# A change to a kernel

A Trainium2 kernel in raw Bass. Each change is traced through the code before it is run; then its result is given, and at the end why.

## The inputs

From the reference program:

~~~python
kernel_name = 'mk_decoder_postln_d2_seqx_r4_80c7e3'
~~~

The reference program's inputs, by name, type and shape:

~~~text
x: float32 [8, 256, 256]
ctx_1024: float32 [8, 120, 256]
L0_attn_kernel: float32 [3, 16, 256, 64]
L0_attn_WO: float32 [1, 1024, 256]
L0_xattn_Wq: float32 [256, 256]
L0_xattn_bq: float32 [256]
L0_xattn_Wk: float32 [256, 256]
L0_xattn_bk: float32 [256]
L0_xattn_Wv: float32 [256, 256]
L0_xattn_bv: float32 [256]
L0_xattn_Wo: float32 [256, 256]
L0_xattn_bo: float32 [256]
L0_ffn_w_gate: float32 [1024, 256]
L0_ffn_w_up: float32 [1024, 256]
L0_ffn_w_down: float32 [256, 1024]
L1_attn_ln1_g: float32 [256]
L1_attn_ln1_b: float32 [256]
L1_attn_ln2_g: float32 [256]
L1_attn_ln2_b: float32 [256]
L1_attn_Wq: float32 [256, 256]
L1_attn_bq: float32 [256]
L1_attn_Wk: float32 [256, 256]
L1_attn_bk: float32 [256]
L1_attn_Wv: float32 [256, 256]
L1_attn_bv: float32 [256]
L1_attn_Wi: float32 [256, 1]
L1_attn_bi: float32 [1]
L1_attn_Wf: float32 [256, 1]
L1_attn_bf: float32 [1]
L1_attn_Wo: float32 [256, 256]
L1_attn_bo: float32 [256]
L1_attn_W1: float32 [256, 768]
L1_attn_b1: float32 [768]
L1_attn_W2: float32 [768, 256]
L1_attn_b2: float32 [256]
L1_xattn_Wq: float32 [256, 256]
L1_xattn_bq: float32 [256]
L1_xattn_Wk1: float32 [256, 256]
L1_xattn_bk1: float32 [256]
L1_xattn_Wk2: float32 [256, 256]
L1_xattn_bk2: float32 [256]
L1_xattn_Wv1: float32 [256, 256]
L1_xattn_bv1: float32 [256]
L1_xattn_Wv2: float32 [256, 256]
L1_xattn_bv2: float32 [256]
L1_xattn_Wo: float32 [256, 256]
L1_xattn_bo: float32 [256]
L1_xattn_g0: float32 [256]
L1_xattn_beta0: float32 [256]
L1_xattn_g1: float32 [256]
L1_xattn_beta1: float32 [256]
L1_ffn_cn_w1: float32 [256, 256]
L1_ffn_cn_b1: float32 [256]
L1_ffn_cn_w2: float32 [256, 128]
L1_ffn_cn_b2: float32 [128]
L1_ffn_cn_w3: float32 [128, 64]
L1_ffn_cn_b3: float32 [64]
L1_ffn_cn_w4: float32 [64, 1]
L1_ffn_cn_b4: float32 [1]
L1_ffn_gc_w1: float32 [256, 128]
L1_ffn_gc_b1: float32 [128]
L1_ffn_gc_w2: float32 [128, 64]
L1_ffn_gc_b2: float32 [64]
L1_ffn_gc_w3: float32 [64, 1]
L1_ffn_gc_b3: float32 [1]
L1_ffn_adaptive_range: float32 [1]
~~~

## The kernel

This version passes the check below. Parts that the changes do not touch are left out, as marked.

~~~python
from contextlib import ExitStack
import concourse.bass as bass
from concourse import mybir
ALU = mybir.AluOpType
ACT = mybir.ActivationFunctionType
AX = mybir.AxisListType
F32 = mybir.dt.float32
BF16 = mybir.dt.bfloat16
P = 128
EPS = 1e-5
MAGIC = 12582912.0
COL_NAMES = ["L0_xattn_bq", "L0_xattn_bk", "L1_attn_ln1_g", "L1_attn_ln1_b", "L1_attn_ln2_g",
             "L1_attn_ln2_b", "L1_attn_b1", "L1_xattn_bq", "L1_xattn_bk1", "L1_xattn_bk2",
             "L1_xattn_g0", "L1_xattn_beta0", "L1_ffn_cn_b1", "L1_ffn_cn_b2", "L1_ffn_gc_b1"]
ROW_NAMES = ["L0_xattn_bv", "L0_xattn_bo", "L1_attn_bv", "L1_attn_bo", "L1_attn_b2",
# ... lines 16 to 18 left out
class Signal:
    def __init__(self, sem, per, before=0, stride=1):
        self.sem, self.per, self.before, self.stride = sem, per, before, stride
    def at(self, it, k):
        return it * self.per + self.before + self.stride * (k - 1) + 1
# ... lines 24 to 32 stand in the diff
    NB = 2
    NI = B // NB
    T = NB * S // P
    TS = S // P
# ... lines 37 to 43 stand in the diff
    G3 = I["L1_ffn_cn_w3"].shape[1]
    CYCLES = 3
    STEPS = (((0, 0),), ((1, 0), (0, 1)), ((1, 1), (0, 2)), ((1, 2),))
    NC = NB * M
    W0 = 1.0 / (DH0 * DH0 * H)
    with ExitStack() as es:
        def sb(name, shape, dt=F32):
            return es.enter_context(nc.sbuf_tensor(name, shape, dt))
        def signal(name, per=1):
            return Signal(es.enter_context(nc.semaphore(name)), per)
        def signals(name, steps, each=1):
            sem = es.enter_context(nc.semaphore(name))
            return {n: Signal(sem, each * len(steps), each * i) for i, n in enumerate(steps)}
# ... lines 57 to 59 left out
        PS = es.enter_context(nc.psum_tensor("PS", [P, 8, 512], F32))
        def bank(n):
            return PS[:, n, :]
        def bank16(n):
            return PS[:, n, :].bitcast(BF16)
# ... lines 65 to 67 left out
        SCORE_1 = (3, 4, 5, 6)
        MLP_OUT = (2, 1)
# ... lines 70 to 76 stand in the diff
        ident16 = sb("ident16", [P, P], BF16)
        upto = sb("upto", [P, S])
# ... lines 79 to 88 left out
        def view(room, first, parts, shape, dt=F32):
            n = 1
            for d in shape:
                n *= d
            words = n if dt == F32 else n // 2
            flat = room[0:parts, first:first + words]
            flat = flat if dt == F32 else flat.bitcast(dt)
            names = ["abcde"[i] for i in range(len(shape))]
            return flat.rearrange("p (%s) -> p %s" % (" ".join(names), " ".join(names)),
                                  **dict(zip(names[1:], shape[1:])))
# ... lines 99 to 102 left out
        xw_names = ["Wq", "Wk", "Wv", "Wo"]
        x0w = {n: sb("x0T" + n, [P, KD, D]) for n in xw_names}
        wg16 = sb("wg16", [P, KD, F0], BF16)
        wu16 = sb("wu16", [P, KD, F0], BF16)
        wd16 = sb("wd16", [P, C0, D], BF16)
        late = sb("late", [P, 8192])
# ... lines 109 to 120 left out
        cols = sb("cols", [P, I["cols"].shape[1]])
# ... lines 122 to 128 left out
        rows = sb("rows", [P, len(ROW_NAMES), D])
# ... lines 130 to 135 left out
        reach7 = sb("reach7", [P, 1])
        w_mean = sb("w_mean", [P, 3])
# ... lines 138 to 144 stand in the diff
        xs["m"] = xs["z0"] = xs["z1"] = xs["1"]
        xs["4"] = xs["2"]
        xs["3"], xs["h"], xs["5"] = (view(r, 0, P, [T, D]) for r in (x3_room, xh_room, x5_room))
# ... lines 148 to 154 stand in the diff
        v0 = view(work, V, P, [T, H * DH0])
        q0 = view(work, Q, P, [J, N])
        k0 = view(work, K, P, [J, NB, S])
        e0 = view(work, E, P, [2, TS, 2, S])
        e0t = view(work, E + 2048, P, [2, 2, TS, S])
# ... lines 160 to 163 left out
        ctxt = sb("ctxt", [P, KD, NC])
# ... lines 165 to 170 left out
        ex = view(work, K + 1024, P, [2, HC, M])
        maxx = sb("maxx", [P, 2, HC])
        ext = view(work, K + 2944, M, [2, HC, S])
# ... lines 174 to 181 left out
        minus_magic = sb("minus_magic", [P, 1])
# ... lines 183 to 242 left out
        gsum = sb("gsum", [P, KD, NB])
        gh1 = sb("gh1", [P, NB])
# ... lines 245 to 255 stand in the diff
        filled = signal("filled")
# ... lines 257 to 275 stand in the diff
        TAIL = {"z0": (10, 2), "z1": (11, 3), "5": (13, 2)}
        EARLY = {"1": (0, 1), "2": (2, 1), "3": (4, 1), "m": (6, 1), "4": (8, 1)}
# ... lines 278 to 284 left out
        q0_done, q0_kept = signal("q0_done", J), signal("q0_kept", J)
        k0_done, k0_kept = signal("k0_done", J), signal("k0_kept", J)
# ... lines 287 to 297 stand in the diff
        v1_done, v1_kept = signal("v1_done", 2), signal("v1_kept", 2)
        UX = NB * KD * TS
        qx_done, qx_kept = signal("qx_done", NB), signal("qx_kept", NB)
        sx_done, mx_done, dx_done, px_done = (signal(n, UX) for n in ("sx_done", "mx_done", "dx_done", "px_done"))
        tx_done, tx_kept = signal("tx_done", UX), signal("tx_kept", UX)
# ... lines 303 to 328 left out
        GX = NB * KD
# ... lines 330 to 332 left out
        o1_kept = signal("o1_kept", GX)
# ... lines 334 to 349 left out
        coef_kept, coef_crossed, coef_ready, x5_scaled = signal_rounds("coef_steps", ("kept", "crossed", "ready", "x5 scaled"), NB)
# ... lines 351 to 354 left out
        N_CONST = 13
        N_ZEROED = 1
# ... lines 357 to 384 stand in the diff
                                 I["L0_attn_kernel"][n, :, k * P:(k + 1) * P, :].rearrange("h p d -> p h d")
                                 ).then_inc(got["v0" if n == 2 else "qk0"].sem, 16)
            load_ctx(sp, 0)
            load_x(sp, 0)
            wo = I["L0_attn_WO"][0].rearrange("(d j e) m -> e d j m", j=J, e=2)
# ... lines 390 to 401 stand in the diff
                sp.dma_start(m_w[n][:, :, :], by_tile(I["L1_attn_" + n], KD)).then_inc(got["attn1"].sem, 16)
            sp.dma_start(w1[:, :, :], by_tile(I["L1_attn_W1"], KD)).then_inc(got["attn1"].sem, 16)
            sp.dma_start(w2[:, :, :], by_tile(I["L1_attn_W2"], C1)).then_inc(got["attn1"].sem, 16)
            for e, n in enumerate(("Wf", "Wi")):
                for k in range(KD):
                    sp.dma_start(wfi[:, k, e:e + 1], I["L1_attn_" + n][k * P:(k + 1) * P, :]).then_inc(got["attn1"].sem, 16)
            for n in ("Wq", "Wo"):
                sp.dma_start(c_w[n][:, :, :], by_tile(I["L1_xattn_" + n], KD)).then_inc(got["x1"].sem, 16)
            for t, n, k in ((n_w1, "cn_w1", KD), (n_w2, "cn_w2", KD), (g_w1, "gc_w1", KD)):
                sp.dma_start(t[:, :, :], by_tile(I["L1_ffn_" + n], k)).then_inc(got["ffn1"].sem, 16)
# ... lines 412 to 422 stand in the diff
        @blk.tensor
        def _(pe):
            def turn(it, name, src, b):
                for c in range(KD):
                    for ts in range(TS):
                        mm = pe.transpose(bank(TURN_BANK[name][b])[:, c * S + ts * P:c * S + (ts + 1) * P],
                                          src[:, TS * b + ts, c * P:(c + 1) * P], ident[:, :])
                mm.then_inc(turned[name].sem, 1)
            def turn_normed(it, name, src, b):
                pe.wait_ge(normed[{"x1": "1", "x4": "4"}.get(name, name)].sem, normed[{"x1": "1", "x4": "4"}.get(name, name)].at(it, b + 1))
# ... lines 433 to 446 left out
            def project_rows(it, lhs, weight, kc, width, t, n):
                for k in range(kc):
# ... lines 449 to 488 stand in the diff
                    mm = pe.matmul(bank(VALUE_FILL[n]), turned_x[:, k, t * P:(t + 1) * P],
                                   wv0[:, k, h * 512:(h + 1) * 512], start=(k == 0), stop=(k == KD - 1))
# ... lines 491 to 500 left out
            def keys0(it, j):
                if j == 0:
                    pe.wait_ge(q0_kept.sem, q0_kept.at(it, J))
                elif j == 4:
                    pe.wait_ge(p1_done.sem, p1_done.at(it - 1, GX * HC))
# ... lines 506 to 509 left out
                else:
                    pe.wait_ge(k0_kept.sem, k0_kept.at(it, min(j, 4)))
                for k in range(KD):
                    mm = pe.matmul(bank(KEY_FILL[j]), wk0[:, k, j * P:(j + 1) * P], turned_x[:, k, :],
                                   start=(k == 0), stop=(k == KD - 1))
                mm.then_inc(k0_done.sem, 1)
            def project_first():
# ... lines 517 to 523 stand in the diff
                    for k in range(KD):
                        mm = pe.matmul(bank(7 - n % 2), turned_x[:, k, t * P:(t + 1) * P],
                                       wv0[:, k, h * 512:(h + 1) * 512], start=(k == 0), stop=(k == KD - 1))
                    mm.then_inc(v0_done.sem, 1)
                pe.wait_ge(got["qk0"].sem, 16 * 2 * KD)
                for j in range(J):
                    if j < 2:
                        pe.wait_ge(v0_kept.sem, 2 * T - 1 + j)
                    else:
                        pe.wait_ge(q0_kept.sem, j - 1)
                    for k in range(KD):
                        mm = pe.matmul(bank(7 - j % 2), wq0[:, k, j * P:(j + 1) * P], turned_x[:, k, :],
                                       start=(k == 0), stop=(k == KD - 1))
                    mm.then_inc(q0_done.sem, 1)
                for j in range(J):
                    if j < 2:
                        pe.wait_ge(q0_kept.sem, J - 1 + j)
                    else:
                        pe.wait_ge(k0_kept.sem, j - 1)
                    for k in range(KD):
                        mm = pe.matmul(bank(7 - j % 2), wk0[:, k, j * P:(j + 1) * P], turned_x[:, k, :],
                                       start=(k == 0), stop=(k == KD - 1))
                    mm.then_inc(k0_done.sem, 1)
            def scores0(it, u, last=None):
                j, b = u // NB, u % NB
                if u == 0:
                    pe.wait_ge(q0_kept.sem, q0_kept.at(it, J))
                    pe.wait_ge(k0_kept.sem, k0_kept.at(it, J - 2))
# ... lines 552 to 556 left out
                if u == NB * (J - 2):
                    pe.wait_ge(k0_kept.sem, k0_kept.at(it, J))
                for st in range(TS):
                    for hh in range(2):
                        rows = slice(hh * DH0, (hh + 1) * DH0)
                        mm = pe.matmul(bank(2 * (u % 2) + hh)[:, st * S:(st + 1) * S],
                                       q0[rows, j, b * S + st * P:b * S + (st + 1) * P],
                                       k0[rows, j, b, :], start=True, stop=True)
                        if st == TS - 1:
                            mm.then_inc(s0_done.sem, 1)
            def turn0(it, u):
# ... lines 568 to 582 stand in the diff
                    pe.wait_ge(summed["out"].sem, summed["out"].at(last, NB))
                pe.wait_ge(t0_kept_v.sem, t0_kept_v.at(it, u + 1))
                pe.wait_ge(t0_kept_a.sem, t0_kept_a.at(it, u + 1))
# ... lines 586 to 596 left out
            def out0(it, t, lo, hi):
                if t == 0 and lo == 0:
                    if first_pass(it):
                        pe.wait_ge(got["o0"].sem, 16 * 2)
                    pe.wait_ge(p0_done.sem, p0_done.at(it, 2 * (U0 - 1)))
                if t == 0:
                    pe.wait_ge(o0_kept.sem, o0_kept.at(it, hi))
                for j in range(lo, hi):
                    mm = pe.matmul(bank(t // 2)[:, (t % 2) * D:(t % 2 + 1) * D], o0t[:, j, t * P:(t + 1) * P], wo0[:, j, :],
# ... lines 606 to 621 stand in the diff
                        mm = pe.matmul(bank(n)[:, c * NC:(c + 1) * NC], weight[:, k, c * P:(c + 1) * P], src[k],
                                       start=(k == 0), stop=(k == KD - 1))
                mm.then_inc(done.sem, 1)
            def context_token_major(n, weight, src, done):
                for b in range(NB):
                    for k in range(KD):
                        mm = pe.matmul(bank(n)[0:M, b * D:(b + 1) * D], src[k][:, b * M:(b + 1) * M], weight[:, k, :],
# ... lines 629 to 635 stand in the diff
                context_token_major(7, x0w["Wv"], [ctxt[:, k, :] for k in range(KD)], vx_done)
            def context1(it, kv):
                if first_pass(it) and kv == 0:
                    pe.wait_ge(got["ctx"].sem, 16 * 4)
# ... lines 640 to 648 left out
            def queries_x(it, b):
                pe.wait_ge(kept["x1"].sem, kept["x1"].at(it, b + 1))
                project_columns(x0w["Wq"], b, 4 + b, turned_a).then_inc(qx_done.sem, 1)
            def scores_x(it, n):
                b, c, st = n // 4, n // 2 % 2, n % 2
# ... lines 654 to 658 left out
                for g in range(2):
                    rows = slice(64 * g, 64 * (g + 1))
                    mm = pe.matmul(bank(SCORE_X[n % 2] + g)[:, 0:4 * M], qx[rows, c, b * S + st * P:b * S + (st + 1) * P],
                                   kxm[rows, n // 2 % 2, :, :], start=True, stop=True)
                mm.then_inc(sx_done.sem, 1)
            def turn_x(it, n):
                pe.wait_ge(px_done.sem, px_done.at(it, n + 1))
                if n > 0:
                    pe.wait_ge(tx_kept.sem, tx_kept.at(it, n))
# ... lines 668 to 674 stand in the diff
                pe.wait_ge(tx_kept.sem, tx_kept.at(it, 2 * m + 2))
                if m == 0:
                    pe.wait_ge(vx_kept.sem, vx_kept.at(it, 1))
# ... lines 678 to 688 left out
            def out_x(it, b):
                pe.wait_ge(ox_kept.sem, ox_kept.at(it, KD * (b + 1)))
                pe.wait_ge(dx_done.sem, dx_done.at(it, UX - 1))
                project_batch(it, oxt, x0w["Wo"], KD, b, TOKEN_X[b]).then_inc(yx_done.sem, 1)
# ... lines 693 to 699 left out
            def gate(it, t):
# ... lines 701 to 708 left out
            def up(it, t):
# ... lines 710 to 723 left out
            def down(it, t):
# ... lines 725 to 741 left out
                pe.wait_ge(got["x1"].sem, 16 * 2)
# ... lines 743 to 782 left out
            def mlp1(it, u):
                b, c0 = u // (C1 // 2), 2 * (u % (C1 // 2))
# ... lines 785 to 800 left out
                pe.wait_ge(kept["x4"].sem, kept["x4"].at(it, b + 1))
                project_columns(c_w["Wq"], b, QUERY_1[b], turned_a).then_inc(q1_done.sem, 1)
            def scores_1(it, n):
# ... lines 804 to 810 left out
                for kv in range(2):
                    for r in (n % HP, n % HP + 1):
                        rows = slice(32 * r, 32 * (r + 1))
# ... lines 814 to 839 left out
                pe.wait_ge(kept["c0"].sem, kept["c0"].at(it, b + 1))
# ... lines 841 to 862 left out
            def global_net_1(it, b, then):
                pe.wait_ge(kept["c0"].sem, kept["c0"].at(it, b + 1))
                if then is not None:
                    pe.wait_ge(k0_kept.sem, k0_kept.at(then, 5))
# ... lines 867 to 899 left out
            def turn_final(it, b, then=None):
# ... lines 901 to 903 left out
                if b == 0 and then is not None:
                    pe.wait_ge(k0_kept.sem, k0_kept.at(then, J - 2))
# ... lines 906 to 919 stand in the diff
                        keys0(it, J - 2)
                    if u + 1 < U0:
                        scores0(it, u + 1, last)
                    if last is not None and u == 0:
                        keys0(it, J - 1)
# ... lines 925 to 927 left out
                    if u in (U0 - 1, U0 + 1):
# ... lines 929 to 939 stand in the diff
                            pe.wait_ge(w_scaled.sem, 1)
# ... lines 941 to 951 stand in the diff
                turn_normed(it, "x1", xs["1"], 0)
# ... lines 953 to 974 left out
                if then is not None:
# ... lines 976 to 982 stand in the diff
                context1(it, 0)
                gate(it, 1)
# ... lines 985 to 987 left out
                up(it, 1)
# ... lines 989 to 1059 left out
            def one_pass(it, last=None, then=None):
# ... lines 1061 to 1063 left out
                if first_pass(it):
                    fold_norms()
                    pe.wait_ge(folded.sem, len(FOLDED))
                    pe.wait_ge(got["ffn1"].sem, 16 * 7)
                    pe.wait_ge(small_ready.sem, N_SMALL)
# ... lines 1069 to 1079 stand in the diff
                one_pass(it, last=it - 1, then=it + 1)
            one_pass(NI - 1, last=NI - 2)
            turn_final(NI - 1, 1)
        @blk.scalar
        def _(act):
            def keep(it, name, b, scale=None, bias=None):
                n = TURN_BANK[name][b]
                act.wait_ge(turned[name].sem, turned[name].at(it, b + 1))
# ... lines 1088 to 1093 left out
                op.then_inc(kept[name].sem, 1)
            def keep_queries(it, b, n, dst, bias, done, signal_kept):
                act.wait_ge(done.sem, done.at(it, b + 1))
                for c in range(KD):
# ... lines 1098 to 1114 stand in the diff
            def keep_q0(it, j):
                act.wait_ge(q0_done.sem, q0_done.at(it, j + 1))
                act.mul(q0[:, j, :], bank(7), W0).then_inc(q0_kept.sem, 1)
            def keep_k0(it, j):
                act.wait_ge(k0_done.sem, k0_done.at(it, j + 1))
                act.copy(k0[:, j, :, :].rearrange("p b s -> p (b s)"), bank(KEY_FILL[j])).then_inc(k0_kept.sem, 1)
            def keep_first():
                for n in range(2 * T):
                    act.wait_ge(v0_done.sem, n + 1)
                    act.copy(v0[:, n // 2, n % 2 * 512:(n % 2 + 1) * 512], bank(7 - n % 2)).then_inc(v0_kept.sem, 1)
# ... lines 1125 to 1127 left out
                for j in range(J):
                    act.wait_ge(k0_done.sem, j + 1)
                    act.copy(k0[:, j, :, :].rearrange("p b s -> p (b s)"), bank(7 - j % 2)).then_inc(k0_kept.sem, 1)
            def exp0(it, u):
# ... lines 1132 to 1145 stand in the diff
            def load_table(function):
                act.activation(table_probe[:, 0:1], minus_magic[:, 0:1], function, scale=0.0)
            def attn0(it, last=None):
                load_table(ACT.Exp)
                for u in range(U0 + 2):
                    if u < U0:
                        exp0(it, u)
                    if last is not None and u < 2:
                        keep_k0(it, J - 2 + u)
                    if u >= 2 and u % 2 == 1:
# ... lines 1156 to 1168 stand in the diff
                    act.activation(ex[:, n % 2, :, :], ex[:, n % 2, :, :], ACT.Exp).then_inc(px_done.sem, 1)
                keep(it, "x1", 0)
# ... lines 1171 to 1178 left out
                for n in range(UX):
                    if n + 1 < UX:
                        exp_x(n + 1)
                    m = n // 2
# ... lines 1183 to 1190 stand in the diff
                if then is not None:
                    keep_v0(then, 6)
                    keep_v0(then, 7)
            def ffn0(it, then=None):
# ... lines 1195 to 1199 left out
                def keep_hidden(t):
                    act.wait_ge(hq_turned.sem, hq_turned.at(it, t + 1))
                    act.copy(hqt[:, t % 2, :, :].rearrange("p c s -> p (c s)"), bank16(2)).then_inc(hq_kept.sem, 1)
# ... lines 1203 to 1246 left out
            def attn1(it, then=None):
# ... lines 1248 to 1269 left out
                def square(u):
                    b, c0 = u // (C1 // 2), 2 * (u % (C1 // 2))
# ... lines 1272 to 1274 left out
                for u in range(C1):
                    c0 = 2 * (u % (C1 // 2))
# ... lines 1277 to 1319 left out
            def coupled_ffn(it, then=None):
                def keep_c0(b):
                    n = TURN_BANK["c0"][b]
                    act.wait_ge(turned["c0"].sem, turned["c0"].at(it, b + 1))
# ... lines 1324 to 1326 left out
                    op.then_inc(kept["c0"].sem, 1)
                def gelu_1(r, b):
# ... lines 1329 to 1332 left out
                    for c in range(KD):
                        src = bank(HIDDEN[b])[:, c * S:(c + 1) * S] if r == 0 else z_now[:, b, c, :]
# ... lines 1335 to 1378 left out
            act.dma_start(cols[:, :], I["cols"]).then_inc(got["cols"].sem, 16)
            act.dma_start(n_b3[:, :], I["L1_ffn_cn_b3"].rearrange("(p c) -> p c", c=1)).then_inc(got["cols"].sem, 16)
            act.dma_start(g_b2[:, :], I["L1_ffn_gc_b2"].rearrange("(p c) -> p c", c=1)).then_inc(got["cols"].sem, 16)
            act.dma_start(rows[:, :, :], I["rows"].partition_broadcast(P)).then_inc(got["rows"].sem, 16)
            act.dma_start(scalars[:, :], I["scalars"].partition_broadcast(P)).then_inc(got["rows"].sem, 16)
            def one_pass(it, last=None, then=None):
# ... lines 1385 to 1387 left out
                if first_pass(it):
                    act.wait_ge(small_ready.sem, N_SMALL)
                attn1(it, then)
                cross1(it, then)
# ... lines 1392 to 1397 stand in the diff
            one_pass(NI - 1, last=NI - 2)
        @blk.vector
        def _(dve):
            def norm_stats(it, name, src, b):
                for t in range(TS * b, TS * b + TS):
                    op = dve.bn_stats(stat[:, t, :], src(t))
# ... lines 1404 to 1434 left out
            def sum_weight(i, n):
                if i == 0:
                    dve.wait_ge(got["ffn0"].sem, 16 * 3)
                dve.tensor_reduce(w_sum[:, i:i + 1], wn[n][:, :, :], AX.XY, ALU.add, apply_absolute_value=True
                                  ).then_inc(w_summed.sem, 1)
            def scale_weights():
                dve.wait_ge(w_totalled.sem, 1)
                dve.tensor_scalar(w_mean[:, :], bank(7)[:, 0:3], 1.0 / (F0 * D), 1e-5, ALU.mult, ALU.max).then_inc(w_scaled.sem, 1)
                dve.wait_ge(w_scaled.sem, 1)
                dve.reciprocal(w_scale[:, :], w_mean[:, :]).then_inc(w_scaled.sem, 1)
            def round_weight(i, n, step):
                flat = wn[n][:, :, :].rearrange("p a b -> p (a b)")
                if step == 0:
                    dve.wait_ge(w_scaled.sem, 2)
                    dve.tensor_scalar(flat, flat, w_scale[:, i:i + 1], MAGIC, ALU.mult, ALU.add).then_inc(w_rounding.sem, 1)
                elif step == 1:
                    dve.wait_ge(w_rounding.sem, 2 * i + 1)
# ... lines 1452 to 1462 stand in the diff
                    dve.tensor_reduce(nmax0[:, u % 2, hh, :], bank(2 * (u % 2) + hh).rearrange("p (t s) -> p t s", t=TS), AX.X, ALU.max,
                                      negate=True).then_inc(m0_done.sem, 1)
            def inverse0(it, u):
                dve.wait_ge(p0_done.sem, p0_done.at(it, 2 * (u + 1)))
                if u > 1:
# ... lines 1468 to 1475 stand in the diff
                    op = dve.tensor_tensor(v1[:, kv, b, :], bank(MLP_OUT[kv])[0:M, b * D:(b + 1) * D],
                                           row["L1_xattn_bv%d" % (kv + 1)][0:M, :], ALU.add)
                op.then_inc(v1_kept.sem, 1)
            def attn0(it, last=None, then=None):
                for u in range(U0 + 2):
                    if u + 1 < U0:
# ... lines 1482 to 1513 left out
                    if u == 8:
                        dve.wait_ge(vx_done.sem, vx_done.at(it, 1))
                        for b in range(NB):
                            op = dve.tensor_tensor(vxp[:, b, :, ::2, :],
# ... lines 1518 to 1525 stand in the diff
                    dve.wait_ge(y0_done.sem, y0_done.at(it, b + 1))
                    dve.tensor_tensor(pair(res, b), halfbank(0, b), pair(xa, b), ALU.add).then_inc(summed["1"].sem, 1)
# ... lines 1528 to 1853 left out
            def sum_out(it, b):
# ... lines 1855 to 1873 left out
                                                  in1=res[:, t, :], op0=ALU.mult, op1=ALU.add)
# ... lines 1875 to 1882 stand in the diff
            dve.wait_ge(got["rows"].sem, 16 * N_ROWS)
            for dst, src, f in ((half_b4, b4, 0.5), (half_gb3, gb3, 0.5), (reach3, reach, 0.3), (reach7, reach, 0.7)):
                dve.tensor_scalar(dst[:, :], src[:, :], f, None, ALU.mult).then_inc(small_ready.sem, 1)
# ... lines 1886 to 1903 left out
        def _(pool):
# ... lines 1905 to 1913 left out
            def fold_gains():
                pool.wait_ge(turned["x1"].sem, turned["x1"].at(0, NB))
# ... lines 1916 to 1987 left out
                pool.wait_ge(turned["x4"].sem, turned["x4"].at(it, NB))
# ... lines 1989 to 2028 left out
            pool.affine_select(out=upto[:, :], in_=upto[:, :], compare_op=ALU.is_ge, fill=0.0, base=0,
                               pattern=[[1, S]], channel_multiplier=-1).then_inc(const_ready.sem, 1)
            pool.affine_select(out=causal[:, :, :], in_=causal[:, :, :], compare_op=ALU.is_ge, fill=-1e9, base=0,
                               pattern=[[-P, TS], [1, S]], channel_multiplier=-1).then_inc(const_ready.sem, 1)
# ... lines 2033 to 2036 left out
            for m in (head_mask, head_mask16):
                pool.affine_select(out=m[:, :], in_=m[:, :], compare_op=ALU.is_ge, fill=0.0, base=DH - 1,
                                   pattern=[[DH, HC]], channel_multiplier=-1).then_inc(const_ready.sem, 1)
            pool.wait_ge(const_ready.sem, N_CONST - 3)
            for q, m in ((quarter_mask, head_mask), (quarter_mask16, head_mask16)):
                pool.tensor_tensor(q[:, :], m[:, 0:HC // 2], m[:, HC // 2:HC], ALU.add).then_inc(const_ready.sem, 1)
            pool.wait_ge(const_ready.sem, N_CONST - 1)
            pool.tensor_tensor(parity_mask16[:, :], quarter_mask16[:, 0:2], quarter_mask16[:, 2:4], ALU.add
                               ).then_inc(const_ready.sem, 1)
            pool.wait_ge(const_ready.sem, N_CONST)
# ... lines 2047 to 2052 left out
_INS = ["x", "ctx_1024", "L0_attn_kernel", "L0_attn_WO",
# ... lines 2054 to 2064 left out
def kernel(**inputs):
# ... lines 2066 to 2070 left out
    arrays, args = {}, {}
    host = {n: _np.asarray(inputs[n]) for n in _INS}
# ... lines 2073 to 2079 stand in the diff
    shape = inputs["x"].shape
    out = nc.dram_tensor("out_0_dram", shape, _mybir.dt.float32, kind="ExternalOutput").ap()
# ... lines 2082 to 2084 left out
~~~

## The check

Each version is built for the chip and then run in the instruction-level simulator with its race detector on. The run must end, and the outputs must be finite and agree with the reference within bounds. A version can fail by a data race, a semaphore race, a deadlock, NaN or inf, wrong values, a read of memory that it has not written, or a refusal by the build. The simulator fills memory that was never written with NaN and refuses most reads of bytes that still belong to an earlier tile.

## Change 1, to the kernel above

~~~diff
--- before.py
+++ after.py
@@ -24,9 +24,9 @@
 def first_pass(it):
     return isinstance(it, int) and it == 0
 def decoder(nc, I, out):
-    x, ctx_in = I["x"], I["ctx_1024"]
+    x = I["x"]
     B, S, D = x.shape
-    M = ctx_in.shape[1]
+    M = I["ctxT"].shape[2]
     H, DH0 = I["L0_attn_kernel"].shape[1], I["L0_attn_kernel"].shape[3]
     DH = D // H
     KD = D // P
@@ -37,7 +37,7 @@
     N = NB * S
     J = H * DH0 // P
     HC = P // DH
-    F0 = I["L0_ffn_w_gate"].shape[0]
+    F0 = I["L0_ffn_w_gate"].shape[1]
     F1 = I["L1_attn_W1"].shape[1]
     C0, C1 = F0 // P, F1 // P
     G2 = I["L1_ffn_cn_w2"].shape[1]
@@ -70,7 +70,7 @@
         QUERY_1 = (2, 0)
         BACK, OUT_1 = (0, 3), (1, 4)
         HIDDEN, TWISTED = (2, 6), (1, 0)
-        TURN_BANK = {"xa": (7, 7), "x1": (0, 1), "h": (0, 1), "m": (0, 1), "x4": (0, 1), "c0": (1, 0)}
+        TURN_BANK = {"x1": (0, 1), "h": (0, 1), "m": (0, 1), "x4": (0, 1), "c0": (1, 0)}
         VALUE_FILL = (7, 6, 7, 7, 7, 7, 7, 7)
         KEY_FILL = (7, 7, 7, 7, 5, 7, 5, 7)
         ident = sb("ident", [P, P])
@@ -138,7 +138,6 @@
         w_scale = sb("w_scale", [P, 3])
         w_sum = sb("w_sum", [P, 3])
         xa = sb("xa", [P, T, D])
-        ctx = sb("ctx", [M, NB, D])
         x3_room, xh_room, x5_room = sb("x3_room", [P, T * D]), sb("xh_room", [P, T * D]), sb("x5_room", [P, T * D])
         x1_room, x2_room = sb("x1_room", [P, T * D]), sb("x2_room", [P, T * D])
         xs = {"1": view(x1_room, 0, P, [T, D]), "2": view(x2_room, 0, P, [T, D])}
@@ -148,7 +147,6 @@
         y = xs["5"]
         res = sb("res", [P, T, D])
         turned_a = sb("turned_a", [P, KD, N])
-        x_t = view(x3_room, 0, P, [T, D])
         turned_x = sb("turned_x", [P, KD, N])
         V, Q, K, E, R = 0, 4096, 8192, 12288, 16384
         work = sb("work", [P, R + 2240])
@@ -245,11 +243,9 @@
         gh2w = view(work, R, G3, [NB, P])
         gth = sb("gth", [P, NB])
         base = sb("base", [P, NB])
-        x0n = {n: view(late, 6144 + 512 * i, P, [KD, D]) for i, n in enumerate(xw_names)}
-        wn = {"gate": view(late, 0, P, [C0, D]), "up": view(late, 2048, P, [C0, D]), "down": view(late, 4096, P, [KD, F0])}
-        wn16 = {n: view(r, 0, P, [2048], BF16) for n, r in zip(("gate", "up", "down"), (x1_room, xh_room, x5_room))}
-        x_in, xt_in = signal("x_in", 16), signal("xt_in", 16)
-        ctx_in_s = signal("ctx_in", 16)
+        wn = {"gate": view(late, 0, P, [KD, F0]), "up": view(late, 2048, P, [KD, F0]), "down": view(late, 4096, P, [C0, D])}
+        x_in, xt_in = signal("x_in", 16), signal("xt_in", 16 * NB)
+        ctx_in_s = signal("ctx_in", 16 * NB)
         got = {n: signal("got_" + n) for n in ("v0", "qk0", "o0", "x0", "ffn0", "ctx", "attn1", "x1", "ffn1",
                                                "cols", "rows")}
         out_sent = signal("out_sent", 16)
@@ -257,19 +253,14 @@
         const_ready = signal("const_ready")
         zeroed = signal("zeroed")
         small_ready = signal("small_ready")
-        prep_turned = signal("prep_turned")
-        prep_kept = signal("prep_kept")
         w_summed = signal("w_summed")
         w_totalled = signal("w_totalled")
         w_scaled = signal("w_scaled")
         w_rounding = signal("w_rounding")
         w_rounded = signal("w_rounded")
-        prep16_turned = signal("prep16_turned")
-        prep16_kept = signal("prep16_kept")
         signs_done = signal("signs_done")
         TURNS = ("x1", "h", "m", "x4", "c0")
         turned, kept = signals("turned", TURNS, NB), signals("turn_kept", TURNS, NB)
-        turned["xa"], kept["xa"] = signal("xa_turned", NB), signal("xa_kept", NB)
         def signals_at(name, steps, each, places):
             sem = es.enter_context(nc.semaphore(name))
             return {n: Signal(sem, each, *places[n]) for n in steps}
@@ -287,11 +278,10 @@
         U0 = J * NB
         s0_done, m0_done, p0_done = signal("s0_done", U0 * 2), signal("m0_done", U0 * 2), signal("p0_done", U0 * 2)
         i0_done, n0_done = signal("i0_done", U0), signal("n0_done", U0)
-        t0_done = signal("t0_done", 2 * U0)
+        t0_done = signal("t0_done", U0)
         t0_kept_v, t0_kept_a = signal("t0_kept_dve", U0), signal("t0_kept_act", U0)
         av0_done, o0_kept = signal("av0_done", U0), signal("o0_kept", J)
         y0_done = signal("y0_done", TS)
-        ctx_turned, ctx_kept = signal("ctx_turned"), signal("ctx_kept")
         kx_done, kx_kept, kxm_done = signal("kx_done"), signal("kx_kept"), signal("kxm_done", NB * KD)
         vx_done, vx_kept = signal("vx_done"), signal("vx_kept")
         k1_done, k1_kept, k1m_done = signal("k1_done", 2), signal("k1_kept", 2), signal("k1m_done", NB * KD)
@@ -357,28 +347,32 @@
         N_SMALL = 10
         N_COLS, N_ROWS = 3, 2
         blk = es.enter_context(nc.Block())
+        def half_of(tile, g):
+            return tile.rearrange("p h t (s e i) -> p (h t s) e i", e=2, i=64)[:, :, g, :]
         def by_tile(w, k):
             return w.rearrange("(k p) n -> p k n", k=k)
         def load_x(sp, it):
             if not first_pass(it):
                 sp.wait_ge(normed["1"].sem, normed["1"].at(it - 1, NB))
             sp.dma_start(xa[:, :, :], x[it * NB:(it + 1) * NB].rearrange("b (t p) d -> p (b t) d", p=P)).then_inc(x_in.sem, 16)
-        def load_x_to_turn(sp, it):
+        def load_turned_x(sp, it):
             if not first_pass(it):
-                sp.wait_ge(turned["xa"].sem, turned["xa"].at(it - 1, NB))
-            if not (isinstance(it, int) and it < 2):
-                sp.wait_ge(o1_kept.sem, o1_kept.at(it - 2, GX))
-            sp.dma_start(x_t[:, :, :], x[it * NB:(it + 1) * NB].rearrange("b (t p) d -> p (b t) d", p=P)).then_inc(xt_in.sem, 16)
+                sp.wait_ge(k0_done.sem, k0_done.at(it - 1, J))
+            for b in range(NB):
+                sp.dma_start(turned_x[:, :, b * S:(b + 1) * S], I["xT"][it * NB + b].rearrange("(k p) s -> p k s", p=P)
+                             ).then_inc(xt_in.sem, 16)
         def load_ctx(sp, it):
             if not first_pass(it):
-                sp.wait_ge(ctx_turned.sem, ctx_turned.per * it)
-            sp.dma_start(ctx[:, :, :], ctx_in[it * NB:(it + 1) * NB].rearrange("b m d -> m b d")).then_inc(ctx_in_s.sem, 16)
+                sp.wait_ge(k1_done.sem, k1_done.at(it - 1, 2))
+            for b in range(NB):
+                sp.dma_start(ctxt[:, :, b * M:(b + 1) * M], I["ctxT"][it * NB + b].rearrange("(k p) m -> p k m", p=P)
+                             ).then_inc(ctx_in_s.sem, 16)
         def store(sp, it):
             sp.wait_ge(normed["out"].sem, normed["out"].at(it, NB))
             sp.dma_start(out[it * NB:(it + 1) * NB].rearrange("b (t p) d -> p (b t) d", p=P), y[:, :, :]).then_inc(out_sent.sem, 16)
         @blk.sync
         def _(sp):
-            load_x_to_turn(sp, 0)
+            load_turned_x(sp, 0)
             for n, w in ((2, wv0), (0, wq0), (1, wk0)):
                 for k in range(KD):
                     sp.dma_start(w[:, k, :].rearrange("p (h d) -> p h d", h=H),
@@ -390,12 +384,11 @@
             for e in range(2):
                 sp.dma_start(wo0[e * DH0:(e + 1) * DH0, :, :], wo[e]).then_inc(got["o0"].sem, 16)
             for n in xw_names:
-                sp.dma_start(x0n[n][:, :, :], by_tile(I["L0_xattn_" + n], KD)).then_inc(got["x0"].sem, 16)
-            for n, k in (("gate", C0), ("up", C0), ("down", KD)):
+                sp.dma_start(x0w[n][:, :, :], by_tile(I["L0_xattn_" + n], KD)).then_inc(got["x0"].sem, 16)
+            for n, k in (("gate", KD), ("up", KD), ("down", C0)):
                 sp.dma_start(wn[n][:, :, :], by_tile(I["L0_ffn_w_" + n], k)).then_inc(got["ffn0"].sem, 16)
-            load_x_to_turn(sp, 1)
-            load_ctx(sp, 1)
-            sp.wait_ge(prep16_kept.sem, 6)
+            load_turned_x(sp, 1)
+            sp.wait_ge(w_rounded.sem, 3)
             for n in ("Wk1", "Wk2", "Wv1", "Wv2"):
                 sp.dma_start(c_w[n][:, :, :], by_tile(I["L1_xattn_" + n], KD)).then_inc(got["ctx"].sem, 16)
             for n in ("Wv", "Wo"):
@@ -412,11 +405,12 @@
             for t, n in ((n_w3, "cn_w3"), (n_w4, "cn_w4"), (g_w2, "gc_w2"), (g_w3, "gc_w3")):
                 sp.dma_start(t[:, :], I["L1_ffn_" + n]).then_inc(got["ffn1"].sem, 16)
             load_x(sp, 1)
+            load_ctx(sp, 1)
             for it in range(1, NI - 1):
-                load_x_to_turn(sp, it + 1)
+                load_turned_x(sp, it + 1)
                 store(sp, it - 1)
+                load_x(sp, it + 1)
                 load_ctx(sp, it + 1)
-                load_x(sp, it + 1)
             store(sp, NI - 2)
             store(sp, NI - 1)
             sp.wait_ge(out_sent.sem, 16 * NI)
@@ -449,40 +443,14 @@
                     mm = pe.matmul(bank(n)[:, (t % 2) * width:(t % 2 + 1) * width], lhs[:, k, t * P:(t + 1) * P],
                                    weight[:, k, :], start=(k == 0), stop=(k == kc - 1))
                 return mm
-            def turn_cross_weights():
-                pe.wait_ge(got["x0"].sem, 16 * len(xw_names))
-                for i, n in enumerate(xw_names):
-                    if i:
-                        pe.wait_ge(prep_kept.sem, i)
-                    for k in range(KD):
-                        for o in range(KD):
-                            mm = pe.transpose(bank(7)[:, k * D + o * P:k * D + (o + 1) * P],
-                                              x0n[n][:, o, k * P:(k + 1) * P], ident[:, :])
-                    mm.then_inc(prep_turned.sem, 1)
             def total_weights():
                 pe.wait_ge(w_summed.sem, 3)
-                pe.wait_ge(ctx_kept.sem, 1)
                 pe.matmul(bank(7)[:, 0:3], ones[:, :], w_sum[:, :], start=True, stop=True).then_inc(w_totalled.sem, 1)
-            def turn_ffn_weights():
-                for i, n in enumerate(("gate", "up", "down")):
-                    pe.wait_ge(w_rounded.sem, i + 1)
-                    for g in range(2):
-                        u = 2 * i + g
-                        if u >= 1:
-                            pe.wait_ge(prep16_kept.sem, u)
-                        for q in range(8):
-                            if n == "down":
-                                k, o = 4 * g + q // 2, q % 2
-                                src = wn16[n][:, o * F0 + k * P:o * F0 + (k + 1) * P]
-                            else:
-                                k, o = g, q
-                                src = wn16[n][:, o * D + k * P:o * D + (k + 1) * P]
-                            mm = pe.transpose(bank16(7)[:, q * P:(q + 1) * P], src, ident16[:, :])
-                        mm.then_inc(prep16_turned.sem, 1)
             def values0(it, n):
                 t, h = n // 2, n % 2
                 if n == 0:
-                    pe.wait_ge(kept["xa"].sem, kept["xa"].at(it, NB))
+                    pe.wait_ge(xt_in.sem, xt_in.at(it, 16 * NB))
+                    pe.wait_ge(vx_kept.sem, vx_kept.at(it - 1, 1))
                 elif n > 1:
                     pe.wait_ge(v0_kept.sem, v0_kept.at(it, n))
                 for k in range(KD):
@@ -517,7 +485,7 @@
                 pe.wait_ge(got["v0"].sem, 16 * KD)
                 for n in range(2 * T):
                     if n == 0:
-                        pe.wait_ge(kept["xa"].sem, NB)
+                        pe.wait_ge(xt_in.sem, 16 * NB)
                     elif n > 1:
                         pe.wait_ge(v0_kept.sem, n - 1)
                     t, h = n // 2, n % 2
@@ -568,15 +536,17 @@
                 pe.wait_ge(n0_done.sem, n0_done.at(it, u + 1))
                 if u == 0:
                     pe.wait_ge(k0_kept.sem, k0_kept.at(it, J - 1))
+                if u > 0:
+                    pe.wait_ge(t0_kept_v.sem, t0_kept_v.at(it, u))
+                    pe.wait_ge(t0_kept_a.sem, t0_kept_a.at(it, u))
                 for hh in range(2):
-                    read = (t0_kept_v, t0_kept_a)[hh]
-                    if u > 0:
-                        pe.wait_ge(read.sem, read.at(it, u))
                     for tt in range(TS):
                         for st in range(TS):
-                            mm = pe.transpose(bank(4 + hh)[:, tt * S + st * P:tt * S + (st + 1) * P],
-                                              e0[:, u % 2, st, hh, tt * P:(tt + 1) * P], ident[:, :])
-                    mm.then_inc(t0_done.sem, 1)
+                            for g in range(2):
+                                rows, place = slice(64 * g, 64 * (g + 1)), 64 * ((hh * TS + tt) * TS + st)
+                                mm = pe.transpose(bank(4 + g)[:, place:place + 64],
+                                                  e0[rows, u % 2, st, hh, tt * P:(tt + 1) * P], ident[rows, rows])
+                mm.then_inc(t0_done.sem, 1)
             def weigh0(it, u, last):
                 j, b = u // NB, u % NB
                 if u == 0 and last is not None:
@@ -606,16 +576,6 @@
                                    start=(j == 0), stop=(j == J - 1))
                 if t % 2 and hi == J:
                     mm.then_inc(y0_done.sem, 1)
-            def turn_context(it):
-                pe.wait_ge(ctx_in_s.sem, ctx_in_s.at(it, 16))
-                if first_pass(it):
-                    pe.wait_ge(prep_kept.sem, 4)
-                pe.wait_ge(k0_kept.sem, k0_kept.at(it, J))
-                for b in range(NB):
-                    for c in range(KD):
-                        mm = pe.transpose(bank(7)[:, c * NC + b * M:c * NC + (b + 1) * M], ctx[:, b, c * P:(c + 1) * P],
-                                          ident[0:M, 0:M])
-                mm.then_inc(ctx_turned.sem, 1)
             def context_feature_major(n, weight, src, done):
                 for c in range(KD):
                     for k in range(KD):
@@ -629,7 +589,10 @@
                                        start=(k == 0), stop=(k == KD - 1))
                 mm.then_inc(done.sem, 1)
             def context0_keys(it):
-                pe.wait_ge(ctx_kept.sem, ctx_kept.at(it, 1))
+                pe.wait_ge(ctx_in_s.sem, ctx_in_s.at(it, 16 * NB))
+                pe.wait_ge(k0_kept.sem, k0_kept.at(it, J))
+                if first_pass(it):
+                    pe.wait_ge(got["x0"].sem, 16 * len(xw_names))
                 context_feature_major(7, x0w["Wk"], [ctxt[:, k, :] for k in range(KD)], kx_done)
             def context0_values(it):
                 pe.wait_ge(kx_kept.sem, kx_kept.at(it, 1))
@@ -668,7 +631,9 @@
                 else:
                     pe.wait_ge(qx_kept.sem, qx_kept.at(it, NB))
                 for h in range(HC):
-                    mm = pe.transpose(bank(4 + h // 4)[0:M, (h % 4) * P:(h % 4 + 1) * P], ex[:, n % 2, h, :], ident[:, :])
+                    for g in range(2):
+                        rows = slice(64 * g, 64 * (g + 1))
+                        mm = pe.transpose(bank(4 + g)[0:M, h * 64:(h + 1) * 64], ex[rows, n % 2, h, :], ident[rows, rows])
                 mm.then_inc(tx_done.sem, 1)
             def weigh_x(it, m, then=None):
                 b, c = m // KD, m % KD
@@ -906,14 +871,6 @@
                 for ts in range(TS):
                     mm = pe.transpose(bank(n)[:, ts * P:(ts + 1) * P], mixed[:, b, ts * P:(ts + 1) * P], ident[:, :])
                 mm.then_inc(final_turned.sem, 1)
-            def turn_input(it, b):
-                if b == 0:
-                    pe.wait_ge(xt_in.sem, xt_in.at(it, 16))
-                    if not first_pass(it):
-                        pe.wait_ge(vx_kept.sem, vx_kept.at(it - 1, 1))
-                else:
-                    pe.wait_ge(kept["xa"].sem, kept["xa"].at(it, b))
-                turn(it, "xa", x_t, b)
             def attn0(it, last=None, then=None):
                 for u in range(U0 + 2):
                     if last is not None and u == 0:
@@ -929,11 +886,6 @@
                         out0(it, u - (U0 - 1), 0, J - 2)
                     if 1 <= u <= U0:
                         turn0(it, u - 1)
-                    if u == 2:
-                        if first_pass(it):
-                            turn_cross_weights()
-                    if u == 4:
-                        turn_context(it)
                     if u == 6:
                         if first_pass(it):
                             total_weights()
@@ -941,11 +893,6 @@
                         context0_keys(it)
                     if u == 8:
                         context0_values(it)
-                    if then is not None and u in (10, 11):
-                        turn_input(then, u - 10)
-                    if u == 14 and first_pass(it):
-                        pe.wait_ge(kept["xa"].sem, kept["xa"].at(1, NB))
-                        turn_ffn_weights()
                 for t in range(T):
                     out0(it, t, (J - 2, 0)[t % 2], J)
             def cross0(it, then=None):
@@ -976,7 +923,7 @@
                     values0(then, 7)
             def ffn0(it, then=None):
                 if first_pass(it):
-                    pe.wait_ge(prep16_kept.sem, 6)
+                    pe.wait_ge(w_rounded.sem, 3)
                 turn_quantized(it, 0)
                 gate(it, 0)
                 up(it, 0)
@@ -1069,11 +1016,9 @@
                 attn1(it, then)
                 cross1(it, then)
                 coupled_ffn(it, then)
+            project_first()
             pe.wait_ge(const_ready.sem, N_CONST)
             pe.wait_ge(zeroed.sem, N_ZEROED)
-            for b in range(NB):
-                turn_input(0, b)
-            project_first()
             scores0(0, 0)
             one_pass(0, then=1)
             for it in range(1, NI - 1):
@@ -1098,17 +1043,6 @@
                     op = act.activation(dst[:, c, b * S:(b + 1) * S], bank(n)[:, c * S:(c + 1) * S], ACT.Identity,
                                         bias=bias[:, c:c + 1])
                 op.then_inc(signal_kept.sem, 1)
-            def keep_cross_weights():
-                for i, n in enumerate(xw_names):
-                    act.wait_ge(prep_turned.sem, i + 1)
-                    act.copy(x0w[n][:, :, :].rearrange("p k d -> p (k d)"), bank(7)).then_inc(prep_kept.sem, 1)
-            def keep_ffn_weights():
-                for i, (n, w) in enumerate((("gate", wg16), ("up", wu16), ("down", wd16))):
-                    for g in range(2):
-                        u = 2 * i + g
-                        act.wait_ge(prep16_turned.sem, u + 1)
-                        dst = w[:, g, :] if n != "down" else w[:, 4 * g:4 * g + 4, :].rearrange("p k d -> p (k d)")
-                        act.copy(dst, bank16(7)).then_inc(prep16_kept.sem, 1)
             def keep_v0(it, n):
                 act.wait_ge(v0_done.sem, v0_done.at(it, n + 1))
                 act.copy(v0[:, n // 2, n % 2 * 512:(n % 2 + 1) * 512], bank(VALUE_FILL[n])).then_inc(v0_kept.sem, 1)
@@ -1132,14 +1066,14 @@
                 for hh in range(2):
                     act.wait_ge(m0_done.sem, m0_done.at(it, 2 * u + hh + 1))
                     if u > 1:
-                        act.wait_ge(t0_done.sem, t0_done.at(it, 2 * (u - 1)))
+                        act.wait_ge(t0_done.sem, t0_done.at(it, u - 1))
                     for st in range(TS):
                         op = act.activation(e0[:, u % 2, st, hh, :], bank(2 * (u % 2) + hh)[:, st * S:(st + 1) * S], ACT.Exp,
                                             bias=nmax0[:, u % 2, hh, st:st + 1], accum_out=sum0[:, u % 2, hh, st:st + 1])
                     op.then_inc(p0_done.sem, 1)
             def keep_e0t(it, u):
-                act.wait_ge(t0_done.sem, t0_done.at(it, 2 * u + 2))
-                act.copy(e0t[:, u % 2, 1, :, :].rearrange("p a b -> p (a b)"), bank(5)).then_inc(t0_kept_a.sem, 1)
+                act.wait_ge(t0_done.sem, t0_done.at(it, u + 1))
+                act.copy(half_of(e0t[:, u % 2, :, :, :], 1), bank(5).rearrange("p (a i) -> p a i", i=64)).then_inc(t0_kept_a.sem, 1)
             def keep_o0(it, j):
                 act.wait_ge(av0_done.sem, av0_done.at(it, NB * (j + 1)))
                 act.copy(o0t[:, j, :], bank(6)).then_inc(o0_kept.sem, 1)
@@ -1156,13 +1090,6 @@
                         keep_o0(it, (u - 2) // 2)
                     if 1 <= u <= U0:
                         keep_e0t(it, u - 1)
-                    if u == 2 and first_pass(it):
-                        keep_cross_weights()
-                    if u == 4:
-                        act.wait_ge(ctx_turned.sem, ctx_turned.at(it, 1))
-                        act.copy(ctxt[:, :, :].rearrange("p k n -> p (k n)"), bank(7)[:, 0:KD * NC]).then_inc(ctx_kept.sem, 1)
-                    if u == 14 and first_pass(it):
-                        keep_ffn_weights()
             def cross0(it, then=None):
                 def exp_x(n):
                     act.wait_ge(dx_done.sem, dx_done.at(it, n + 1))
@@ -1183,8 +1110,8 @@
                     act.wait_ge(tx_done.sem, tx_done.at(it, n + 1))
                     if m > 1:
                         act.wait_ge(avx_done.sem, avx_done.at(it, m - 1))
-                    act.copy(ext[:, m % 2, :, n % 2 * P:(n % 2 + 1) * P],
-                             PS[0:M, 4:6, :].rearrange("p a (h s) -> p (a h) s", s=P)).then_inc(tx_kept.sem, 1)
+                    act.copy(ext[:, m % 2, :, n % 2 * P:(n % 2 + 1) * P].rearrange("p h (g s) -> p g h s", g=2),
+                             PS[0:M, 4:6, :].rearrange("p g (h s) -> p g h s", s=64)).then_inc(tx_kept.sem, 1)
                     if then is not None and n % 2 == 0:
                         keep_v0(then, 2 + n // 2)
                 load_table(ACT.Silu)
@@ -1392,6 +1319,7 @@
                 coupled_ffn(it, then)
             act.wait_ge(got["cols"].sem, 16 * N_COLS)
             keep_first()
+            act.wait_ge(const_ready.sem, N_CONST)
             one_pass(0, then=1)
             for it in range(1, NI - 1):
                 one_pass(it, last=it - 1, then=it + 1)
@@ -1452,11 +1380,8 @@
                     dve.tensor_scalar(flat, flat, MAGIC, 1.0, ALU.subtract, ALU.min).then_inc(w_rounding.sem, 1)
                 else:
                     dve.wait_ge(w_rounding.sem, 2 * i + 2)
-                    dve.tensor_scalar(wn16[n][:, :], flat, -1.0, None, ALU.max).then_inc(w_rounded.sem, 1)
-            def keep_input(it, b):
-                dve.wait_ge(turned["xa"].sem, turned["xa"].at(it, b + 1))
-                dve.tensor_copy(turned_x[:, :, b * S:(b + 1) * S], bank(7).rearrange("p (c s) -> p c s", c=KD)
-                                ).then_inc(kept["xa"].sem, 1)
+                    dst = {"gate": wg16, "up": wu16, "down": wd16}[n][:, :, :].rearrange("p a b -> p (a b)")
+                    dve.tensor_scalar(dst, flat, -1.0, None, ALU.max).then_inc(w_rounded.sem, 1)
             def max0(it, u):
                 for hh in range(2):
                     dve.wait_ge(s0_done.sem, s0_done.at(it, 2 * u + hh + 1))
@@ -1468,8 +1393,8 @@
                     dve.wait_ge(n0_done.sem, n0_done.at(it, u - 1))
                 dve.reciprocal(inv0[:, u % 2, :, :], sum0[:, u % 2, :, :]).then_inc(i0_done.sem, 1)
             def keep_e0t(it, u):
-                dve.wait_ge(t0_done.sem, t0_done.at(it, 2 * u + 1))
-                dve.tensor_copy(e0t[:, u % 2, 0, :, :].rearrange("p a b -> p (a b)"), bank(4)).then_inc(t0_kept_v.sem, 1)
+                dve.wait_ge(t0_done.sem, t0_done.at(it, u + 1))
+                dve.tensor_copy(half_of(e0t[:, u % 2, :, :, :], 0), bank(4).rearrange("p (a i) -> p a i", i=64)).then_inc(t0_kept_v.sem, 1)
             def keep_context_values(it, kv):
                 dve.wait_ge(v1_done.sem, v1_done.at(it, kv + 1))
                 for b in range(NB):
@@ -1518,8 +1443,6 @@
                                                    bank(7)[0:M, b * D:(b + 1) * D].rearrange("p (a e d) -> p a e d", e=2, d=DH),
                                                    row["L0_xattn_bv"][0:M, :].rearrange("p (a e d) -> p a e d", e=2, d=DH), ALU.add)
                         op.then_inc(vx_kept.sem, 1)
-                    if then is not None and u in (10, 11):
-                        keep_input(then, u - 10)
             def cross0(it):
                 dve.wait_ge(x_in.sem, x_in.at(it, 16))
                 def sum_1(b):
@@ -1875,8 +1798,6 @@
                 op.then_inc(summed["out"].sem, 1)
             dve.memset(vxp[:, :, :, :, :], 0.0)
             dve.memset(v1p[:, :, :, :, :, :], 0.0).then_inc(zeroed.sem, 1)
-            for b in range(NB):
-                keep_input(0, b)
             dve.wait_ge(zeroed.sem, 1)
             dve.wait_ge(const_ready.sem, N_CONST)
             dve.wait_ge(got["cols"].sem, 16 * N_COLS)
@@ -2073,7 +1994,10 @@
     host["cols"] = _np.concatenate([host[n].reshape(-1, P).T for n in COL_NAMES], axis=1)
     host["rows"] = _np.stack([host[n] for n in ROW_NAMES])
     host["scalars"] = _np.concatenate([host[n] for n in SCALAR_NAMES])
-    for name in _INS + ["cols", "rows", "scalars"]:
+    host["xT"], host["ctxT"] = host["x"].transpose(0, 2, 1), host["ctx_1024"].transpose(0, 2, 1)
+    for n in ("L0_xattn_Wq", "L0_xattn_Wk", "L0_xattn_Wv", "L0_xattn_Wo", "L0_ffn_w_gate", "L0_ffn_w_up", "L0_ffn_w_down"):
+        host[n] = host[n].T
+    for name in [n for n in _INS if n != "ctx_1024"] + ["cols", "rows", "scalars", "xT", "ctxT"]:
         a = _np.ascontiguousarray(host[name])
         arrays[f"in_{name}_dram"] = a
         args[name] = nc.dram_tensor(f"in_{name}_dram", a.shape, _mybir.dt.from_np(a.dtype), kind="ExternalInput").ap()
~~~

### Trace

1. Hunks, in order.
- Shapes: `M` from `ctxT`, `F0` from axis 1 of the gate weight, now transposed on the host.
- `TURN_BANK["xa"]`, `ctx`, `x_t`, `x0n`, `wn16` and the prep, xa and ctx turn signals are removed.
- `wn` views swap shapes. `xt_in` and `ctx_in_s` count `16 * NB` per pass. `t0_done` counts `U0` per pass.
- New `half_of`. `load_turned_x` and `load_ctx` DMA straight into `turned_x` and `ctxt`.
- SP: `x0w` loaded directly, `w_rounded >= 3` replaces `prep16_kept >= 6`, `load_ctx` moves later.
- PE: prep transposes removed; `total_weights` loses `ctx_kept`; `values0`, `project_first`, `context0_keys` and `ffn0` get new waits.
- `turn0` and `turn_x` become 64-row transposes into banks 4 and 5.
- `project_first()` moves ahead of the `const_ready` and `zeroed` waits.
- ACT: new `t0_done` counts, new `e0t` and `ext` copy patterns, a `const_ready` wait.
- DVE: `round_weight` writes `wg16`/`wu16`/`wd16`; `keep_e0t` changes; `keep_input` goes.
- Host: `xT`, `ctxT`, seven transposed weights.

2. Sizes. `turned_x[:, k, :]` fills a bank, so N = 512, S = 256, TS = 2. `x0n` held 512 words, so KD·D = 512, D = 256, KD = 2. `wn` holds 2048 words, so F0 = 1024, C0 = 8. The V room of 4096 words gives H·DH0 = 1024, J = 8, U0 = 16. The new `wn` views are 2·1024 and 8·256, 2048 words each, and match `wg16`, `wu16`, `wd16`. SBUF only shrinks.

3. Does `load_turned_x` overwrite `turned_x` under a reader? The readers for pass `it-1` are the value, query and key matmuls. The last is `keys0(it-1, J-1)`, whose final matmul brings `k0_done` to `at(it-1, J)` = 8·it. For it = 1 that is 8, reached at the end of `project_first`. For it = 2 it is 16, reached at u = 0 of pass 1. The Trainium skill, "TensorE: Matmul & The Clock Gate", states that matmuls complete in program order, so the count covers the earlier readers.

4. Is `xt_in` met by the wrong increments? `xt_in.at(it, 32)` = 32·it + 32, the full count of both DMAs. `values0(1, 0)` waits for 64. The pass-2 loads need `k0_done` 16, which follows `values0(1, 0)` on PE. Only one pair is ever in flight.

5. `ctxt` and `ctx_in_s`. `context0_keys(0)` waits for 32, pass 1 for 64. `load_ctx(it)` waits `k1_done.at(it-1, 2)`. `ctxt` is read by `context0_keys`, `context0_values` and `context1(it, kv)`. If the kv = 1 value matmuls read `ctxt` after the second `k1_done` increment, the DMA races them. The body of `context1` and its second call are left out, so this is open and unshown.

6. SP order and deadlock. `load_turned_x(1)` needs only `project_first`, whose weights were issued earlier. `w_rounded >= 3` needs `got["ffn0"]`, already issued, and `total_weights` at u = 6, after `turn0` and before `context0_keys`, whose `x0` and ctx loads precede the wait. `load_ctx(1)` needs `context1(0, 1)`, which needs `got["ctx"]`, issued above it. In the loop, `load_turned_x(it+1)` clears at u = 0 of pass `it`, `store(it-1)` early in that pass, `load_x(it+1)` in `cross0(it)`, `load_ctx(it+1)` in `ffn0(it)` or later. Each consumer lies after its release point, and no cycle forms.

7. Reuse of `late`. The later weights land there after `w_rounded >= 3`. Each increment sits on the last reader of one `flat`, after that weight's `w_rounding` chain. `x0n` is gone, so no other early tenant remains. `ffn0` waits on the same count before reading the bf16 weights.

8. Bank 7 around `total_weights` in pass 0, which lost `ctx_kept`. The earlier bank 7 reader is now `keep_first`'s copy of `k0`, `bank(7 - j % 2)`, last at j = 6. `turn0(0, 0)` waits `k0_kept.at(0, J - 1)` = 7, which is that copy, at u = 1. After it, `pe.wait_ge(w_scaled.sem, 1)` covers DVE's read of `bank(7)[:, 0:3]` before `context0_keys` writes the bank. In later passes `KEY_FILL[7]` = 7, and `context0_keys` now carries `k0_kept.at(it, J)` itself.

9. Bank 7 at `values0(it, 0)`. The old chain ran through `vx_kept` and `kept["xa"]`. The new line waits `vx_kept.at(it - 1, 1)` directly, the DVE read of bank 7 at u = 8. The removed `kept["xa"]` wait at u = 14 guarded only removed transposes. The `o1_kept` wait guarded `x_t`, which no longer exists.

10. `turn0` indices. `place` = 64·((hh·2 + tt)·2 + st) runs 0 to 448, eight blocks of 64, one bank. The input `e0[rows, ..., tt*P:(tt+1)*P]` is [64, 128], the output [128, 64], with `ident[rows, rows]` a 64×64 identity starting on the same partition. `e0t[:, u%2]` is [2, TS, S]. `half_of` splits S = 256 as s = 2, e = 2, i = 64, so the column is st·128 + g·64 + i. The merged `(h t s)` has strides 512, 256, 128 and merges evenly; its index equals `place`/64. For hh = 1, tt = 0, st = 1, g = 1: block 5 of bank 5 goes to `e0t[.., 1, 0, 192:256]`, queries 192 to 255. The values are those of the old layout.

11. Do the two row tiles collide? The Trainium skill, "PSUM — Partial Sum Buffer", forbids different row tiles writing one bank at once. Rows 0:64 write only bank 4 and rows 64:128 only bank 5. The next different user of bank 5 or 4 follows a kept wait: `keys0` into bank 5 at u = 0 precedes `k0_kept.at(it, J - 1)`, and `weigh0(15)` waits both `t0_kept` counts of 16 before `queries_x`.

12. `t0_done` counts. One increment per `u`. DVE reads bank 4 and ACT bank 5 at `u + 1`, after all 16 transposes. `turn0(u)` waits both kept counts at `u`. `exp0(2)` waits `at(it, 1)`, the end of `turn0(0)`, last reader of `e0[:, 0]`; `exp0(15)` waits 14, `turn0(13)`. DVE and ACT write interleaved, disjoint 256-byte runs of `e0t`. Each slot's earlier reader `weigh0(u-2)` precedes `turn0(u)` on PE.

13. `turn_x`. The old `h // 4` over two banks gives HC = 8, so `h * 64` ends at 512. The copy reads [M, g = 2, h = 8, 64] and writes `ext` column n%2·128 + g·64 + s of head h. Three free dims on each side, matching. Entry waits `tx_kept.at(it, n)` or `qx_kept` still free both banks.

14. Moved `project_first`. It reads `turned_x`, `wv0`, `wq0`, `wk0`, each behind a DMA count, and no constant. ACT formerly reached `const_ready` through PE; its new wait stands before `load_table` reads `minus_magic`. `keep_first` needs no constant in the printed lines. `x0w` is first read in `context0_keys(0)` behind `got["x0"]` = 64.

15. Host transposes. `x0w[p, k, d]` was W[d, k·128 + p], which `by_tile(W.T)` gives. The weight mean sums all elements, whatever the layout.

16. No printed line shows a fault. The riskiest new access is the DMA into `ctxt`, held by `sp.wait_ge(k1_done.sem, k1_done.at(it - 1, 2))`, whose sufficiency rests on omitted lines. The half-row transposes are closed by `bank(4 + g)`. The forecast is a pass, with a race as the next most likely outcome.

Verdict before the run: it passes the check (chance of passing: 66 in 100).

### Result

The version passed the check. It also gave the right result on a Trainium2 chip.

## Why change 1 passed

A near version failed with a data race:

~~~text
RaceCondition: Single-core race (core 0)
READ(minus_magic) without proper synchronization with prior op WRITE(minus_magic) which is Pool instruction #12, but this READ is only synchronized with Pool instructions through #4.
Prior Instruction I-11837 :  PL Memset out=[dt.float32@minus_magic_set:[[1, 128], [1, 1]]] mode=Const constant=3409969152  update:S[const_ready]++1
Current Instruction I-6155 : ACT Activation out=[dt.float32@table_probe_set:[[1, 128], [1, 1]]] in=[dt.float32@minus_magic_set:[[1, 128], [1, 1]], 0, 0, 0] func=ActivationFunctionType.Exp 
~~~

From that version to this one:

~~~diff
--- before.py
+++ after.py
@@ -1320,4 +1320,5 @@
             act.wait_ge(got["cols"].sem, 16 * N_COLS)
             keep_first()
+            act.wait_ge(const_ready.sem, N_CONST)
             one_pass(0, then=1)
             for it in range(1, NI - 1):
~~~

The weak place is the move of `project_first()` ahead of `pe.wait_ge(const_ready.sem, N_CONST)`. Before the change ScalarE needed no wait of its own. PE waited for `const_ready` and ran `turn_input`, DVE ran `keep_input`, `project_first` waited on `kept["xa"]`, and `keep_first` waited on `v0_done`. That chain put every constant before ScalarE's first pass. Now `v0_done`, `q0_done` and `k0_done` rise without passing `const_ready`.

`exp0` is still covered, through `m0_done`, `s0_done` and `scores0(0, 0)`, which follows PE's wait. `load_table(ACT.Exp)` is not: it opens `attn0` with no wait and reads `minus_magic[:, 0:1]`.

The near version lacks only `act.wait_ge(const_ready.sem, N_CONST)`. Its message names the pair: I-11837, the Pool memset of `minus_magic` that increments `const_ready`, and I-6155, the Exp activation into `table_probe`, which is `load_table`. The read was ordered after Pool instruction #4, while the write is #12. With the added line ScalarE waits for the full count of 13, which includes that memset.

The rule comes from the Trainium skill, "Trainium Architecture — The Big Picture": engines run in parallel and are ordered only by semaphores. The message applies it to this read although `scale=0.0`. The near version on a chip: not run.

The trace in hindsight. Step 14 decided it: it saw that ScalarE lost its path to `const_ready` through PE and that the new wait precedes the read of `minus_magic`. Step 16 ranked the `ctxt` DMA as riskiest instead of that read.

Left-out lines carried step 5 (body of `context1`), step 6 (where `store` and `load_ctx` are released), step 7 (the views of `late`), steps 11 and 12 (the call of `weigh0`) and step 14 (the writer of `minus_magic`, which the message shows to be a Pool memset).

The pass settles step 5's doubt for the checker: the race detector found no race on `ctxt` behind `k1_done.at(it - 1, 2)`, and the run ended without deadlock.

To carry over. When work is moved ahead of one engine's wait in raw Bass, list the other engines that were ordered only through that wait, and check their first instructions that carry no wait of their own, a table-loading dummy activation included.
